# Schedule of the row-maximum units across attention pairs: start offset, turn places and the matching loops on the tensor and vector engines

A Trainium2 kernel in raw Bass, reviewed for correctness before it was run.

## The reference

~~~python
import numpy as np
import jax
import jax.numpy as jnp
def _softmax(x, axis=-1):
    return jax.nn.softmax(x, axis=axis)
def _gelu(x):
    return jax.nn.gelu(x, approximate=True)
def _silu(x):
    return jax.nn.silu(x)
def _sigmoid(x):
    return jax.nn.sigmoid(x)
def _layernorm(x, axis=-1, eps=1e-05):
    m = jnp.mean(x, axis=axis, keepdims=True)
    v = jnp.var(x, axis=axis, keepdims=True)
    return (x - m) / jnp.sqrt(v + eps)
def _scatter_add(tgt, idx, src, axis=0):
    return tgt.at[idx].add(src)
def _segment_sum(src, seg, n):
    return jax.ops.segment_sum(src, seg, n)
kernel_name = 'mk_macaron_d1_jaxref_r8_d86179'
def setup_inputs(seed: int=0):
    np.random.seed(seed)
    _w = jnp.asarray
    def _L0_attn_setup():
        import jax, jax.numpy as jnp
        import numpy as np
        import math
        D_MODEL, D_C, D_R, NH = (128, 128, 32, 16)
        HD = D_MODEL // NH
        B, T = (2, 256)
        def _rope_tables(T, d_R):
            inv_freq = 1.0 / 10000.0 ** (jnp.arange(0, d_R, 2, dtype=jnp.float32) / d_R)
            t = jnp.arange(T, dtype=jnp.float32)
            freqs = jnp.outer(t, inv_freq)
            return (jnp.cos(freqs), jnp.sin(freqs))
        def _rotary_apply(x, cos, sin):
            d = x.shape[-1]
            x1, x2 = (x[..., :d // 2], x[..., d // 2:])
            return jnp.concatenate([x1 * cos - x2 * sin, x2 * cos + x1 * sin], axis=-1)
        key = jax.random.key(seed)
        ks = jax.random.split(key, 8)
        s = lambda fan_in: 1.0 / math.sqrt(fan_in)
        return {'x': jax.random.normal(ks[0], (B, T, D_MODEL), jnp.float32), 'W_kv_down': jax.random.normal(ks[1], (D_MODEL, D_C), jnp.float32) * s(D_MODEL), 'W_k_up': jax.random.normal(ks[2], (D_C, D_MODEL), jnp.float32) * s(D_C), 'W_v_up': jax.random.normal(ks[3], (D_C, D_MODEL), jnp.float32) * s(D_C), 'W_q': jax.random.normal(ks[4], (D_MODEL, D_MODEL), jnp.float32) * s(D_MODEL), 'W_q_rope': jax.random.normal(ks[5], (D_MODEL, D_R), jnp.float32) * s(D_MODEL), 'W_k_rope': jax.random.normal(ks[6], (D_C, D_R), jnp.float32) * s(D_C), 'W_o': jax.random.normal(ks[7], (D_MODEL, D_MODEL), jnp.float32) * s(D_MODEL)}
    _L0_attn_in = _L0_attn_setup()
    def _L0_ffn_setup():
        import jax, jax.numpy as jnp
        import numpy as np
        TOP_K = 8
        NUM_EXPERTS = 32
        CAPACITY = 128
        key = jax.random.key(seed)
        k1, k2, k3, k4 = jax.random.split(key, 4)
        B, S, H, E, F = (2, 128, 128, NUM_EXPERTS, 96)
        return {'hidden_states': jax.random.normal(k1, (B, S, H), dtype=jnp.float32), 'gate_weight': jax.random.normal(k2, (E, H), dtype=jnp.float32) * 0.02, 'gate_up_proj': jax.random.normal(k3, (E, 2 * F, H), dtype=jnp.float32) * 0.02, 'down_proj': jax.random.normal(k4, (E, H, F), dtype=jnp.float32) * 0.02}
    _L0_ffn_in = _L0_ffn_setup()
    _d = {'L0_attn_x': _L0_attn_in['x'], 'L0_attn_W_kv_down': _L0_attn_in['W_kv_down'], 'L0_attn_W_k_up': _L0_attn_in['W_k_up'], 'L0_attn_W_v_up': _L0_attn_in['W_v_up'], 'L0_attn_W_q': _L0_attn_in['W_q'], 'L0_attn_W_q_rope': _L0_attn_in['W_q_rope'], 'L0_attn_W_k_rope': _L0_attn_in['W_k_rope'], 'L0_attn_W_o': _L0_attn_in['W_o'], 'L0_ffn_gate_weight': _L0_ffn_in['gate_weight'], 'L0_ffn_gate_up_proj': _L0_ffn_in['gate_up_proj'], 'L0_ffn_down_proj': _L0_ffn_in['down_proj']}
    _x0 = _d['L0_attn_x']
    _d['L0_attn_x'] = jax.random.normal(jax.random.fold_in(jax.random.key(seed), 1), (2, 1024, 128), dtype=_x0.dtype)
    del _x0
    return _d
def reference(L0_attn_x, L0_attn_W_kv_down, L0_attn_W_k_up, L0_attn_W_v_up, L0_attn_W_q, L0_attn_W_q_rope, L0_attn_W_k_rope, L0_attn_W_o, L0_ffn_gate_weight, L0_ffn_gate_up_proj, L0_ffn_down_proj):
    def _L0_attn_ref(x, W_kv_down, W_k_up, W_v_up, W_q, W_q_rope, W_k_rope, W_o):
        import jax, jax.numpy as jnp
        import numpy as np
        import math
        D_MODEL, D_C, D_R, NH = (128, 128, 32, 16)
        HD = D_MODEL // NH
        B, T = (2, 256)
        def _rope_tables(T, d_R):
            inv_freq = 1.0 / 10000.0 ** (jnp.arange(0, d_R, 2, dtype=jnp.float32) / d_R)
            t = jnp.arange(T, dtype=jnp.float32)
            freqs = jnp.outer(t, inv_freq)
            return (jnp.cos(freqs), jnp.sin(freqs))
        def _rotary_apply(x, cos, sin):
            d = x.shape[-1]
            x1, x2 = (x[..., :d // 2], x[..., d // 2:])
            return jnp.concatenate([x1 * cos - x2 * sin, x2 * cos + x1 * sin], axis=-1)
        Bb, Tt, _ = x.shape
        cos, sin = _rope_tables(Tt, D_R)
        cos = cos[None]
        sin = sin[None]
        c_kv = x @ W_kv_down
        k_rope = _rotary_apply(c_kv @ W_k_rope, cos, sin)
        k = (c_kv @ W_k_up).reshape(Bb, Tt, NH, HD)
        v = (c_kv @ W_v_up).reshape(Bb, Tt, NH, HD)
        q = (x @ W_q).reshape(Bb, Tt, NH, HD)
        q_rope = _rotary_apply(x @ W_q_rope, cos, sin)
        scale = math.sqrt(HD + D_R)
        scores = jnp.einsum('bqhd,bkhd->bhqk', q, k)
        scores = scores + jnp.einsum('bqr,bkr->bqk', q_rope, k_rope)[:, None]
        scores = scores / scale
        causal = jnp.triu(jnp.ones((Tt, Tt), dtype=bool), k=1)
        scores = jnp.where(causal[None, None], -jnp.inf, scores)
        w = jax.nn.softmax(scores, axis=-1)
        attn = jnp.einsum('bhqk,bkhd->bqhd', w, v).reshape(Bb, Tt, D_MODEL)
        return attn @ W_o
    def _L0_ffn_ref(hidden_states, gate_weight, gate_up_proj, down_proj):
        import jax, jax.numpy as jnp
        import numpy as np
        TOP_K = 8
        NUM_EXPERTS = 32
        CAPACITY = 128
        B, S, H = hidden_states.shape
        E = gate_weight.shape[0]
        N = B * S
        x = hidden_states.reshape(N, H)
        logits = x @ gate_weight.T
        probs = jax.nn.softmax(logits.astype(jnp.float32), axis=-1)
        topw, topi = jax.lax.top_k(probs, TOP_K)
        topw = topw / topw.sum(-1, keepdims=True)
        topw = topw.astype(x.dtype)
        flat_e = topi.reshape(-1)
        flat_w = topw.reshape(-1)
        flat_x = jnp.repeat(x, TOP_K, axis=0)
        oh = jax.nn.one_hot(flat_e, E, dtype=jnp.int32)
        pos = (jnp.cumsum(oh, axis=0) * oh).sum(-1) - 1
        buf = jnp.zeros((E, CAPACITY, H), x.dtype).at[flat_e, pos].set(flat_x, mode='drop')
        gu = jnp.einsum('ech,efh->ecf', buf, gate_up_proj)
        gate, up = jnp.split(gu, 2, axis=-1)
        h = jax.nn.silu(gate) * up
        eo = jnp.einsum('ecf,ehf->ech', h, down_proj)
        tok_out = eo.at[flat_e, pos].get(mode='fill', fill_value=0)
        out = (tok_out * flat_w[:, None]).reshape(N, TOP_K, H).sum(1)
        return out.reshape(B, S, H)
    x = L0_attn_x
    x = x + 0.5 * _L0_ffn_ref(_layernorm(x, axis=-1), L0_ffn_gate_weight, L0_ffn_gate_up_proj, L0_ffn_down_proj)
    x = x + _L0_attn_ref(_layernorm(x, axis=-1), L0_attn_W_kv_down, L0_attn_W_k_up, L0_attn_W_v_up, L0_attn_W_q, L0_attn_W_q_rope, L0_attn_W_k_rope, L0_attn_W_o)
    x = x + 0.5 * _L0_ffn_ref(_layernorm(x, axis=-1), L0_ffn_gate_weight, L0_ffn_gate_up_proj, L0_ffn_down_proj)
    return x
_drawn_inputs = setup_inputs
def setup_inputs(seed=0):
    import zlib
    import numpy as np
    out = dict(_drawn_inputs(seed))
    spreads = {}
    factors = {'L0_ffn_gate_weight': 8.0, 'L0_ffn_gate_up_proj': 8.0, 'L0_ffn_down_proj': 8.0}
    for name, (base, spread) in spreads.items():
        noise = np.random.default_rng([zlib.crc32(name.encode()), seed]).standard_normal(out[name].shape)
        drawn = base * np.exp(spread * noise) if base else spread * noise
        out[name] = jnp.asarray(drawn.astype(out[name].dtype))
    for name, factor in factors.items():
        out[name] = (out[name] * factor).astype(out[name].dtype)
    return out
~~~

## The kernel before

This version passed the check below.

Parts that the change does not touch are left out, as marked.

~~~python
from contextlib import ExitStack
import numpy as np
import concourse.bass as bass
from concourse import mybir
F32 = mybir.dt.float32
F32R = mybir.dt.float32r
BF16 = mybir.dt.bfloat16
ALU = mybir.AluOpType
ACT = mybir.ActivationFunctionType
AX = mybir.AxisListType
P = 128
B, T, D = 2, 1024, 128
N = B * T
NT = N // P
TB = T // P
NH, HD, DR = 16, 8, 32
E, F, TOPK, CAP = 32, 96, 8, 128
CE = 4
NCH = E // CE
BANK = 512
NPAIR = NH // 2
ROPE3 = 3 * DR
NOPE3 = 3 * HD
ROWS = ROPE3 + NOPE3
VW = 32
SCALE = 1.0 / float(np.sqrt(HD + DR))
EPS = 1e-5
UNROUTED = 4096.0
MASKED = -1e30
LOWEST = -3e38
TAKEN = -1e38
NG = 4
TG = NT // NG
LEAST = CAP * E // TOPK // P + 1
NEAR = (LEAST + 1) * P
RING = 2
WRING = 4
STILL = LEAST - 2
HALFQ = T // BANK
STEPS = [(0, 0), (0, 1), (0, 2), (0, 3), (1, 0), (1, 1), (1, 2), (1, 3), (1, 7), (1, 6), (1, 5), (1, 4)]
EARLY = max(n for n, (j, i) in enumerate(STEPS) if j == 0 or i < BANK // P)
OPENS = [min(n for n, (jj, _) in enumerate(STEPS) if jj == j) for j in range(T // BANK)]
CLOSES = [max(n for n, (jj, _) in enumerate(STEPS) if jj == j) for j in range(T // BANK)]
NS = len(STEPS)
DIAG = [n for n, (j, i) in enumerate(STEPS) if i * P >= j * BANK]
UNITS = []
for jt in range(TB):
    for o in range(0, (jt + 1) * P, BANK):
        w = min(BANK, (jt + 1) * P - o)
        nq = BANK // w if BANK % w == 0 else 1
        UNITS += [(jt, o, w, q, nq) for q in range(0, 4, nq)]
EARLYU = sum(1 for u in UNITS if u[0] < BANK // P)
NU = len(UNITS)
def column(b, t):
    return (t // BANK * B + b) * BANK + t % BANK
def turn_bank(n, i):
    return WBANK[i] if n == 2 and i < RING else i % RING
def piece(c):
    return slice(column(c // HALFQ, c % HALFQ * BANK), column(c // HALFQ, c % HALFQ * BANK) + BANK)
SHARE = [4, 3, 2, 2, 4, 4, 4, 4, 2, 2, 3, 4]
AHEAD = SHARE[NS - 1]
LATE = OPENS[1]
TH = BANK // P
BEFORE = [AHEAD + sum(SHARE[:n]) for n in range(NS + 1)]
LATETURN, OLDOUT, EARLYTURN, NEWOUT = 0, 1, 3, CLOSES[0] + 2
MBANKS = 3
def quarter(n, k):
    return BEFORE[n] + SHARE[n] * k // 4
TURNPLACES = [quarter(n, 2) for n in (LATETURN, OLDOUT, EARLYTURN, NEWOUT)]
ROUND = NU + len(TURNPLACES)
def unit_place(m):
    return m + sum(1 for v in TURNPLACES if v <= m)
def turn_place(i):
    return TURNPLACES[i] + i
def ring_bank(place):
    return 7 - place % MBANKS
def out_bank(pair, j):
    return ring_bank(turn_place((3, 1)[j])) if pair + 1 + j < NPAIR else 5
NC = N // BANK
YORDER = (2, 3, 1, 0)
HORDER = (0, 2, 1, 3)
ORDER = ((0, 1, 2, 3), YORDER, HORDER)
TORDER = ((0, 1, 2, 3), YORDER, HORDER, HORDER)
WBANK = (6, 7, 2, 3)
LBANK = ((2, 7), (6, 7))
PBANK = ((2, 3), (6, 5))
VALUES = [4 * NC + 2 + 4 * g for g in range(NG)]
NOPES = [(0, 0), (1, 0), (0, 2), (1, 2), (0, 1), (1, 1), (0, 3), (1, 3)]
ASM = [(side, c, h) for side in range(2) for h in range(2) for c in range(N // BANK)]
ASMBANK = ((2, 3, 4, 5), (0, 6, 7, 2), (3, 4, 5, 1), (0, 6, 7, 2))
NB = 6
BYDVE = [3] + [k for k in range(N // BANK, len(ASM)) if k % 4 >= 2]
def asm_outs(k):
    return k + 1 - sum(1 for v in BYDVE if v <= k), sum(1 for v in BYDVE if v <= k)
def build(nc, x_in, w_kv_down, w_k_up, w_v_up, w_q, w_q_rope, w_k_rope, w_o,
          gate_weight, gate_up_proj, down_proj, squares, cos3, sin3, iota, tokinfo, out):
    ctx = ExitStack()
    def sb(name, shape, dt=F32, stack=None):
        return (stack or ctx).enter_context(nc.sbuf_tensor(name, shape, dt))
    def sem(name):
        return ctx.enter_context(nc.semaphore(name))
    def flat(a):
        return a.rearrange("p a b -> p (a b)")
    def flat3(a):
        return a.rearrange("p a b c -> p (a b c)")
    def raw(a):
        return a.bitcast(F32)
    with ctx:
        guT_d = nc.dram_tensor("guT_d", [NCH, P, CE * 2 * F], F32).ap()
        dnT_d = nc.dram_tensor("dnT_d", [NCH, F, CE * D], F32).ap()
        kn_d = nc.dram_tensor("kn_d", [2, NH * HD, N], F32).ap()
        qn_d = nc.dram_tensor("qn_d", [2, NH * HD, N], F32).ap()
        x = sb("x", [P, NT, D])
        xn = sb("xn", [P, NT, D])
        xnT = sb("xnT", [D, N])
        sq = sb("sq", [P, 4, P])
        ident = sq[:, 0, :]
        identb = sb("identb", [P, P], BF16)
        beforeb = sb("beforeb", [P, P], BF16)
        maskQw = sb("maskQw", [P, 2 * P], BF16)
        maskQ = maskQw[:, P:2 * P]
        onesb = sb("onesb", [P, P], BF16)
        zerosb = sb("zerosb", [P, BANK], BF16)
        gate_n = sb("gate_n", [E, D])
        gateT = sb("gateT", [D, E])
        iota_s = sb("iota_s", [P, N])
        iotab = sb("iotab", [P, P], BF16)
        tokinfo_s = sb("tokinfo_s", [P, NT, 2])
        stats = sb("stats", [P, NT, 6])
        mv = sb("mv", [P, NT, 2])
        var = sb("var", [P, NT])
        sd = sb("sd", [P, NT])
        rstd = sb("rstd", [P, NT])
        wat = sb("wat", [P, 5, D])
# ... lines 135 to 184 left out
        V = sb("V", [P, NT, NH, HD], F32, att)
# ... lines 186 to 210 left out
        ps = ctx.enter_context(nc.psum_tensor("ps", [P, 8, BANK], F32))
# ... lines 212 to 268 left out
        def _(e):
# ... lines 270 to 313 left out
            def pair_step(pair, p, half):
                stage_shift(pair + 1, 1 - p, 0)
                e.wait_ge(scores_done, pair * 2 * NS + 2 * EARLY + 2)
                stage_pair(pair + RING, p, 0)
                e.wait_ge(scores_done, (pair + 1) * 2 * NS)
                stage_pair(pair + RING, p, 1)
                stage_shift(pair + 1, 1 - p, 1)
# ... lines 321 to 328 left out
            stage_shift(0, 0, 1)
            ring_loop(e, pair_step, 0, NPAIR - RING - 1)
            for j in range(HALFQ):
                stage_shift(NPAIR - 1, 1, j)
            e.wait_ge(added, 2 * NG + RING)
            for c in range(RING, NCH):
# ... lines 335 to 342 left out
        def _(e):
# ... lines 344 to 397 left out
            def stage_values(pair, p):
                e.wait_ge(pv_done, NS * (pair + 1))
                e.tensor_copy(Vst[p][:, :, :, 0:HD], V[:, :, bass.ds(pair * 2, 2), :]).then_inc(vst_ready, 1)
            def causal(pair, p):
                for n in DIAG:
                    j, kt = STEPS[n]
                    lo = kt * P - j * BANK
                    for b in range(B):
                        e.wait_ge(probs_ready, pair * 2 * NS + 2 * n + b + 1 + RING)
                        block = probs[n % RING][:, 2 * b:2 * b + 2, lo:lo + P]
                        e.affine_select(block, block, [[0, 2], [1, P]], ALU.is_ge, zero, base=0, channel_multiplier=-1).then_inc(masked, 1)
                    if n == DIAG[3] and pair + 1 < NPAIR:
                        stage_values(pair + 1, 1 - p)
            for k, (side, c, h) in enumerate(ASM):
# ... lines 412 to 429 left out
            stage_values(0, 0)
            for pair in range(NPAIR):
                causal(pair, pair % RING)
            e.wait_ge(vst_ready, NPAIR)
            e.wait_ge(wo_done, 1)
            split(1)
        @blk.scalar
        def _(e):
# ... lines 438 to 478 left out
            def experts(k):
# ... lines 480 to 483 left out
                def step(c, p, h=0, first=False, last=False):
                    e.wait_ge(gu_done, k * NCH + c + 1 + RING)
                    e.wait_ge(silu_step, 2 * (k * NCH + c) + 1)
                    e.activation(flat(th[:, :, :]), ps[0:F, 1, :], ACT.Tanh, scale=0.5).then_inc(th_ready, 1)
                    if first and k == 0:
                        copy_weights(6)
                    if not last and not first:
                        gather_out(c + 1, 1 - p)
                    e.wait_ge(eo_done, k * NCH + c + 1 + RING)
# ... lines 493 to 510 left out
                for i, j in enumerate(YORDER):
# ... lines 512 to 515 left out
                    e.activation(yT[:, j * BANK:(j + 1) * BANK], ps[:, 4 + j, :], ACT.Copy).then_inc(yT_ready, 1)
                    if k == 0 and i == 1:
                        table_for(ACT.Sqrt)
            def copy_weights(c):
# ... lines 520 to 606 left out
            def copy_values(pair, j):
                e.wait_ge(pv_done, (pair + 2) * NS + CLOSES[j] + 1)
                e.wait_ge(o_turned, pair * 2 + j + 1)
                e.activation(oS[j][:, :], ps[:, 4, :], ACT.Copy).then_inc(oS_ready, 1)
            def pair_step(pair, p, half, first=False):
                if first:
                    e.wait_ge(nl_ready, 2 * NC)
                for n, (j, kt) in enumerate(STEPS):
                    lo = max(0, kt * P - j * BANK)
                    for b in range(B):
                        e.wait_ge(scores_done, pair * 2 * NS + 2 * n + b + 1)
                        if b == 0:
                            e.wait_ge(pv_done, (pair + 2) * NS + n + 1 - RING)
                        e.activation(probs[n % RING][:, 2 * b:2 * b + 2, lo:BANK], ps[:, 2 * b:2 * b + 2, lo:BANK],
                                     ACT.Exp, scale=SCALE).then_inc(probs_ready, 1)
                    if n == 0 and not first:
                        copy_values(pair - 1, 1)
                    if n == CLOSES[0] + 1:
                        copy_values(pair, 0)
            pair_step(0, 0, 0, first=True)
            ring_loop(e, pair_step, 1, NPAIR - 2)
            pair_step(NPAIR - 1, 1, 0)
            table_for(ACT.Sqrt)
            copy_values(NPAIR - 1, 1)
            root(2, 0)
            root(2, 1)
# ... lines 633 to 656 left out
        def _(e):
# ... lines 658 to 701 left out
            def best(k, i):
                g = ORDER[2 * k][i]
                e.wait_ge(lg_copied, k * NG + i + 1)
                for t in tiles(g):
                    e.max(t8[:, t, :], lg[:, t, :]).then_inc(top8, 1)
                e.wait_ge(top8, k * NT + (i + 1) * TG)
                for t in tiles(g):
# ... lines 709 to 721 left out
            def active(k):
                a0 = 3 * k
                e.tensor_reduce(least[:, TG:NT], pos_of(k, 1, NG)[0:1], AX.X, ALU.min).then_inc(act_step, 1)
                e.wait_ge(act_step, a0 + 1)
                e.tensor_scalar(least[:, TG:NT], least[:, TG:NT], float(CAP), None, ALU.is_lt).then_inc(act_step, 1)
                e.wait_ge(act_step, a0 + 2)
                e.tensor_reduce(nactf[:, :], least[:, TG:NT], AX.X, ALU.add).then_inc(act_step, 1)
                e.wait_ge(act_step, a0 + 3)
                e.tensor_scalar(nact[:, :], nactf[:, :], float(TG), float(LEAST), ALU.add, ALU.max).then_inc(nact_ready, 1)
            def below_best(k):
                e.wait_ge(top8, (k + 1) * NT)
# ... lines 733 to 774 left out
            def half_early():
# ... lines 776 to 782 left out
                for i in range(RING):
                    moment(2, i)
                    variance(2, i)
                normalise(NPAIR - 1, 1)
                norm(2, 0)
            def choose_second():
# ... lines 789 to 824 left out
            def experts(k):
# ... lines 826 to 849 left out
                def step(c, p):
# ... lines 851 to 862 left out
                    elif c >= 1:
                        place_far(c - 1, 1 - p)
                        place_near(c - 1, 1 - p)
                    if not last and c >= 1:
                        slots(c + 1, 1 - p)
                    if c + 2 < NCH:
# ... lines 869 to 924 left out
            norm(1, NG - 2)
            norm(1, NG - 1)
            def rotate(side):
                e.wait_ge(rope_done, side + 1)
                e.tensor_tensor(ra[side][:, :], ps[:, 4 + 2 * side, :], cs[:, 0, :], ALU.mult).then_inc(ra_ready, 1)
                if side:
                    e.wait_ge(rsum_ready, side)
                e.tensor_tensor(rb[:, :], ps[:, 5 + 2 * side, :], cs[:, 1, :], ALU.mult).then_inc(rb_ready, 1)
                e.wait_ge(ra_ready, side + 1)
                e.wait_ge(rb_ready, side + 1)
                e.tensor_tensor(ra[side][:, :], ra[side][:, :], rb[:, :], ALU.add).then_inc(rsum_ready, 1)
            def rope_low(side):
                e.wait_ge(hi_ready, side + 1)
                e.tensor_tensor(rl[side][:, :], ra[side][:, :], rh[side][:, :], ALU.subtract).then_inc(lo_ready, 1)
            def low_rest(side):
                e.wait_ge(lowh_ready, side + 1)
                e.tensor_tensor(ll[side][:, :], ps[:, side, :], lh[side][:, :], ALU.subtract).then_inc(lowl_ready, 1)
            e.wait_ge(w_stored, 32 * (NCH - RING))
            e.wait_ge(cs_in, 16 * 2 * NC)
            rotate(0)
            low_rest(0)
            rope_low(0)
            rotate(1)
            low_rest(1)
            rope_low(1)
            for k in BYDVE:
                side, c, h = ASM[k]
                e.wait_ge(asm_done, k + 1)
                e.tensor_copy((Qst, Kst)[side][0][h][0:ROWS, piece(c)], ps[0:ROWS, ASMBANK[k // NC][c], :]).then_inc(asm_dve, 1)
            def maxima(pair, first, last):
                for m in range(first, last):
                    jt, o, w, q, nq = UNITS[m]
                    s = ps[:, ring_bank(unit_place(m)), 0:nq * w]
                    to = mxh[0 if jt < TH else 1 + o // BANK][:, q:q + nq, jt % TH]
                    e.wait_ge(mscores_done, pair * NU + m + 1)
                    if nq == 1 and o + w == (jt + 1) * P:
                        if pair * NU + m >= RING:
                            e.wait_ge(mx_ready, pair * NU + m + 1)
                        e.tensor_tensor_reduce(summed[m % RING][:, 0:w], s, maskf[:, BANK - w:BANK], 1.0, LOWEST,
                                               ALU.add, ALU.max, to).then_inc(mx_ready, 1)
                    else:
                        e.tensor_reduce(to, s.rearrange("p (q k) -> p q k", k=w), AX.X, ALU.max).then_inc(mx_ready, 1)
            def shift(pair, j):
                if pair >= 1:
                    e.wait_ge(shift_in[j][(pair - 1) % RING], 32 * ((pair - 1) // RING + 1))
                e.wait_ge(mx_turned, 2 * pair + j + 2)
                e.tensor_scalar(shf[j][:, :], ps[0:4 * TH, ring_bank(turn_place((2, 0)[j])), 0:P], -1.0, None, ALU.mult).then_inc(shf_ready, 1)
            def join(pair):
                e.wait_ge(mx_ready, (pair + 1) * NU + RING)
                e.tensor_tensor(mx[:, :, :], mxh[1][:, :, :], mxh[2][:, :, :], ALU.max).then_inc(mx_joined, 1)
            def normalise(pair, j):
                u = pair * 2 + j
                e.wait_ge(o_turned, u + 3)
                o = ps[:, out_bank(pair, j), :].rearrange("p (t s c) -> p t s c", t=4, s=4)
                e.wait_ge(attn_ready, u + 2)
                e.reciprocal(ord_[:, :, :], o[:, :, :, HD]).then_inc(oden_ready, 1)
                e.wait_ge(oden_ready, u + 1)
                for b in range(B):
                    dst = attn[:, b * TB + 4 * j:b * TB + 4 * j + 4, pair * 2 * HD:(pair + 1) * 2 * HD].rearrange("p t (h c) -> p t h c", h=2)
                    ins = e.tensor_tensor(dst, o[:, :, 2 * b:2 * b + 2, 0:HD],
                                          ord_[:, :, 2 * b:2 * b + 2].unsqueeze(3).broadcast_to([P, 4, 2, HD]), ALU.mult)
                ins.then_inc(attn_ready, 1)
            def attend(pair, first=False, last=False):
                late, old, early, new = TURNPLACES
                if last:
                    shift(pair, 1)
                    normalise(pair - 1, 1)
                    normalise(pair, 0)
                    half_early()
                    return
                maxima(pair + 1, AHEAD, late)
                shift(pair, 1)
                maxima(pair + 1, late, old)
                if not first:
                    normalise(pair - 1, 1)
                maxima(pair + 1, old, early)
                shift(pair + 1, 0)
                maxima(pair + 1, early, new)
                normalise(pair, 0)
                maxima(pair + 1, new, NU)
                join(pair + 1)
                if pair + 2 < NPAIR:
                    maxima(pair + 2, 0, AHEAD)
            e.wait_ge(mask_const, 2)
            maxima(0, 0, TURNPLACES[2])
            shift(0, 0)
            maxima(0, TURNPLACES[2], NU)
            join(0)
            maxima(1, 0, AHEAD)
            for pair in range(NPAIR):
                attend(pair, first=pair == 0, last=pair == NPAIR - 1)
            route(1)
            experts(1)
            for g in range(NG):
                add(2, g)
        @blk.tensor
        def _(e):
            e.sem_inc(gu_done, RING)
            e.sem_inc(eo_done, RING)
            e.sem_inc(combined, 2 * CE)
            e.sem_inc(mx_ready, RING)
            e.sem_inc(probs_ready, RING)
            e.sem_inc(pv_done, 2 * NS)
            e.sem_inc(oS_ready, 2)
            e.sem_inc(o_turned, 2)
            def idle_work(bank, times):
                for _ in range(times):
                    e.matmul(ps[:, bank, :], zerosb[:, 0:P], zerosb[:, :], start=True, stop=True, skip_group_check=True)
            def turn(n, i, src, idle=0):
                g = TORDER[n][i]
                e.wait_ge(xnT_ready, n * NG + i + 1)
                idle_work(turn_bank(n, i), idle)
                if n != 2:
                    e.wait_ge(xn_ready, (n - n // 3) * NT + (i + 1) * TG)
                for q in range(TG):
                    ins = e.transpose(ps[:, turn_bank(n, i), q * P:(q + 1) * P], src[:, g * TG + q, :], ident)
                ins.then_inc(turned, 1)
            def logits(k, i, idle=1):
                g = ORDER[2 * k][i]
                if i >= RING:
                    e.wait_ge(lg_copied, k * NG + i - RING + 1)
                idle_work(LBANK[k][i % RING], idle)
                e.wait_ge(xnT_ready, 3 * k * NG + i + 1 + RING)
                for t in range(g * TG, (g + 1) * TG):
                    ins = e.matmul(ps[:, LBANK[k][i % RING], t * E:(t + 1) * E], xnT[:, t * P:(t + 1) * P], gateT[:, :], start=True, stop=True)
                ins.then_inc(logits_done, 1)
            def turn_weights(c, idle=1):
                e.wait_ge(w_copied, 2 * c + 1)
                idle_work(4, idle)
                e.wait_ge(nat_in[c % WRING], 32 * (c // WRING + 1))
                for q in range(2 * CE):
                    ins = e.transpose(ps[:, 4 + q // CE, (q % CE) * F:(q % CE + 1) * F], wgn[c % WRING][:, q, :], ident[0:F, 0:F])
                ins.then_inc(gu_turned, 1)
                e.wait_ge(w_copied, 2 * c + 2)
                for q in range(CE):
                    ins = e.transpose(ps[0:F, 6, q * D:(q + 1) * D], wdn[c % WRING][:, q, :], ident)
                ins.then_inc(w_turned, 1)
            def positions(k, i):
                g = ORDER[2 * k][i]
                e.wait_ge(routed, k * NG + i + 1)
                own, rest = PBANK[k]
                if g == 0:
                    e.wait_ge(lg_copied, k * NG + 3)
                    e.matmul(ps[:, own, 0:TG * E], beforeb[:, :], flat(maskb[:, 0:TG, :]), start=True, stop=False, skip_group_check=True)
                    for t in range(TG - 1):
                        ins = e.matmul(ps[:, own, (t + 1) * E:TG * E].rearrange("p (t e) -> p t e", e=E), onesb[:, :],
                                       maskb[:, t:t + 1, :].broadcast_to([P, TG - 1 - t, E]), start=False, stop=t == TG - 2, skip_group_check=True)
                    ins.then_inc(pos_done, 1)
                    e.matmul(ps[:, rest, TG * E:], zerosb[:, 0:P], zerosb[:, TG * E:], start=True, stop=False, skip_group_check=True)
                else:
                    e.matmul(ps[:, rest, g * TG * E:(g + 1) * TG * E], beforeb[:, :], flat(maskb[:, g * TG:(g + 1) * TG, :]), start=False, stop=False, skip_group_check=True)
                for t in range(g * TG, (g + 1) * TG):
                    to = max(t + 1, TG)
                    if to < NT:
                        ins = e.matmul(ps[:, rest, to * E:].rearrange("p (t e) -> p t e", e=E), onesb[:, :],
                                       maskb[:, t:t + 1, :].broadcast_to([P, NT - to, E]), start=False, stop=t == NT - 2, skip_group_check=True)
                if g == NG - 1:
                    ins.then_inc(pos_done, 1)
            def experts(k):
# ... lines 1084 to 1086 left out
                def index(c, p, t, first=False, last=False):
                    for q in range(CE):
                        ins = e.matmul(ps[:, 3, q * 8:q * 8 + 5], onehot[p][:, bass.ds(t, 1), q, :].rearrange("p o c -> p (o c)"),
                                       info[:, :, bass.ds(t, 1), c * CE + q].rearrange("p w a -> p (w a)"),
                                       start=first and q == 0, stop=last, skip_group_check=True)
                    if last:
                        ins.then_inc(indexed, 1)
                def gather_tile(c, p, t, with_index, first=False, last=False):
                    for part in range(3):
                        ins = e.matmul(ps[:, 0, :], xp[:, bass.ds(t, 1), part, :].rearrange("p o d -> p (o d)"),
                                       onehot[p][:, bass.ds(t, 1), :, :].rearrange("p o e c -> p (o e c)"),
                                       start=first and part == 0, stop=last and part == 2, skip_group_check=True)
                    if last:
                        ins.then_inc(gathered, 1)
# ... lines 1101 to 1131 left out
                def close(p):
# ... lines 1133 to 1135 left out
                    for q in range(CE):
                        e.wait_ge(eol_ready, 2 * ((k + 1) * NCH + 1) - (q < 2))
                        e.wait_ge(placed, ((k + 1) * NCH - 1 + RING) * CE + q + 1)
                        for w in (eoh, eol):
                            ins = e.matmul(ps[:, 5, 0:NEAR - BANK], w[p][:, q, :], place[q][:, BANK:NEAR], start=False,
                                           stop=q == CE - 1 and w is eol, skip_group_check=True)
                    ins.then_inc(y_closed, 1)
                    turn_sums(1)
                    for q in range(CE):
                        for w in (eoh, eol):
                            ins = e.matmul(ps[:, 4, :], w[p][:, q, :], place[q][:, 0:BANK], start=False,
                                           stop=q == CE - 1 and w is eol, skip_group_check=True)
                        ins.then_inc(combined, 1)
                    for i in range(2, NG):
# ... lines 1150 to 1316 left out
            def beside(m):
                if m % 2 == 0 and m // 2 < 2 * NC:
                    nope(m // 2)
                if m in VALUES:
# ... lines 1321 to 1331 left out
            def bank_free(pair, place):
# ... lines 1333 to 1335 left out
                if pair < 0:
                    by_act, by_dve = asm_outs(len(ASM) - 1)
                    e.wait_ge(asm_act, by_act)
                    e.wait_ge(asm_dve, by_dve)
                elif place == turns[0] and pair >= 1:
                    e.wait_ge(shf_ready, 2 * pair + 1)
                elif place == turns[1] and pair >= 2:
                    e.wait_ge(attn_ready, 2 * pair)
                elif place == turns[2]:
                    e.wait_ge(shf_ready, 2 * pair + 2)
                elif place == turns[3] and pair >= 1:
                    e.wait_ge(attn_ready, 2 * pair + 1)
                elif place in turns:
                    bank_free(pair, place - MBANKS)
                else:
                    e.wait_ge(mx_ready, pair * NU + place - sum(1 for v in turns if v < place) + 1 + RING)
            def maxima(pair, first, last, with_values=False):
                p, half = pair % RING, pair // RING
                for m in range(first, last):
                    jt, o, w, q0, nq = UNITS[m]
                    if m == 0 and pair == 1:
                        e.wait_ge(rope_copied, 4 * NC)
                    if m == 0:
                        e.wait_ge(stage_in[0][p], 128 * (half + 1))
                    elif m == EARLYU:
                        e.wait_ge(stage_in[1][p], 128 * (half + 1))
                    bank = ring_bank(unit_place(m))
                    bank_free(pair, unit_place(m) - MBANKS)
                    covered = nq > 1
                    if covered:
                        e.matmul(ps[:, bank, :].rearrange("p (q k) -> p q k", k=w), identb[:, :],
                                 maskQw[:, 2 * P - w:2 * P].unsqueeze(1).broadcast_to([P, nq, w]), start=True, stop=False, skip_group_check=True)
                    for i in range(nq):
                        h, b = (q0 + i) // B, (q0 + i) % B
                        ins = e.matmul(ps[:, bank, i * w:(i + 1) * w], Qst[p][h][0:ROWS, column(b, jt * P):column(b, jt * P) + P],
                                       Kst[p][h][0:ROWS, column(b, o):column(b, o) + w], start=not covered,
                                       stop=True, skip_group_check=True)
                    ins.then_inc(mscores_done, 1)
                    if with_values:
                        beside(m)
            def turn_maxima(pair, j):
                place = turn_place((2, 0)[j])
                if j == 0:
                    e.wait_ge(mx_ready, pair * NU + EARLYU + RING)
                    bank_free(pair, place - MBANKS)
                else:
                    e.wait_ge(mx_joined, pair + 1)
                    if pair + 1 < NPAIR:
                        bank_free(pair + 1, place - MBANKS)
                e.transpose(ps[0:4 * TH, ring_bank(place), 0:P], (mxh[0], mx)[j][:, :, :].rearrange("p q t -> p (q t)"), ident).then_inc(mx_turned, 1)
            def scores(pair, n, unit=None):
                p = pair % RING
                j, kt = STEPS[n]
                lo = max(0, kt * P - j * BANK)
                for b in range(B):
                    e.wait_ge(probs_ready, pair * 2 * NS + 2 * n + b + 1)
                    for h in range(2):
                        ins = e.matmul(ps[:, 2 * b + h, lo:BANK], Kst[p][h][0:ROWS + 1, column(b, kt * P):column(b, kt * P) + P],
                                       Qst[p][h][0:ROWS + 1, column(b, j * BANK) + lo:column(b, j * BANK) + BANK],
                                       start=True, stop=True, skip_group_check=True)
                        if h == 1:
                            ins.then_inc(scores_done, 1)
                    if unit:
                        unit(n - 1, b)
            maxima(0, 0, TURNPLACES[2], with_values=True)
            turn_maxima(0, 0)
            maxima(0, TURNPLACES[2], NU - 4, with_values=True)
            e.wait_ge(v_ready, NG)
            e.wait_ge(ones_in, 16 * 2 * RING)
            e.wait_ge(shift_in[0][0], 32)
            scores(0, 0)
            maxima(0, NU - 4, NU)
            maxima(1, 0, AHEAD)
            e.wait_ge(vst_const, 2 * RING)
            def turn_out(pair, j):
                u = pair * 2 + j
                e.wait_ge(oS_ready, u + 1 + 2)
                if pair + 1 + j < NPAIR:
                    bank_free(pair + 1 + j, turn_place((3, 1)[j]) - MBANKS)
                else:
                    e.wait_ge(shf_ready, 2 * NPAIR + 1)
                    e.wait_ge(attn_ready, u + 2)
                for q in range(4):
                    ins = e.transpose(ps[:, out_bank(pair, j), q * P:(q + 1) * P], oS[j][:, q * P:(q + 1) * P], ident)
                ins.then_inc(o_turned, 1)
            def project_out(i):
                g = HORDER[i]
                e.wait_ge(xnT_ready, 2 * NG + i + 1 + RING)
                for t in range(g * TG, (g + 1) * TG):
                    ins = e.matmul(ps[:, WBANK[i], (t - g * TG) * D:(t - g * TG + 1) * D], xnT[:, t * P:(t + 1) * P], wat[:, 4, :], start=True, stop=True)
                ins.then_inc(wo_done, 1)
            def pair_step(pair, first=False, last=False):
                p, half = pair % RING, pair // RING
                e.wait_ge(vst_ready, pair + 1)
                def unit(n, k):
                    a, b = quarter(n, k), quarter(n, k + 1)
                    if not last:
                        maxima(pair + 1, a, min(b, NU))
                    if pair + 2 < NPAIR and b > NU:
                        maxima(pair + 2, max(a, NU) - NU, b - NU)
                def weighted(n):
                    j, kt = STEPS[n]
                    lo = max(0, kt * P - j * BANK)
                    e.wait_ge(probs_ready, pair * 2 * NS + 2 * n + 2 + RING)
                    if n in DIAG:
                        e.wait_ge(masked, pair * B * len(DIAG) + B * (DIAG.index(n) + 1))
                    if n == OPENS[j]:
                        e.wait_ge(oS_ready, pair * 2 + j + 2)
                    for q in range(4):
                        b, h = q // 2, q % 2
                        ins = e.matmul(ps[VW * q:VW * (q + 1), 4, lo:BANK], Vst[p][:, b * TB + kt, h, :], probs[n % RING][:, q, lo:BANK],
                                       start=(n == OPENS[j]), stop=(n == CLOSES[j]), skip_group_check=True)
                        if q == 3:
                            ins.then_inc(pv_done, 1)
                for n in range(NS):
                    if n + 1 == LATE:
                        e.wait_ge(shift_in[1][p], 32 * (half + 1))
                    if n + 1 < NS:
                        scores(pair, n + 1, unit)
                    elif not last:
                        e.wait_ge(shift_in[0][1 - p], 32 * (half + p + 1))
                        scores(pair + 1, 0)
                        unit(n, 0)
                        unit(n, 1)
                    if last and n == NS - 3:
                        e.wait_ge(attn_ready, 2 * NPAIR + 1)
                        for i in range(RING):
                            turn(2, i, attn)
                    if last and n == NS - 2:
                        for i in range(RING):
                            project_out(i)
                    weighted(n)
                    if n == LATETURN:
                        turn_maxima(pair, 1)
                    if n == OLDOUT and not first:
                        turn_out(pair - 1, 1)
                    if n == EARLYTURN and not last:
                        turn_maxima(pair + 1, 0)
                    if n == NEWOUT:
                        turn_out(pair, 0)
                    unit(n, 2)
                    unit(n, 3)
            for pair in range(NPAIR):
                pair_step(pair, first=pair == 0, last=pair == NPAIR - 1)
            idle_work(0, 6)
            turn_out(NPAIR - 1, 1)
            idle_work(1, 2)
            e.wait_ge(attn_ready, 2 * NPAIR + 2)
            for i in range(RING, NG):
                turn(2, i, attn)
            for i in range(RING, NG):
                project_out(i)
            turn(3, 0, xn, 2)
            turn(3, 1, xn, 2)
            logits(1, 0, 1)
            logits(1, 1, 1)
            turn(3, 2, xn, 4)
            turn(3, 3, xn, 12)
            logits(1, 2, 2)
            logits(1, 3, 1)
            positions(1, 0)
            positions(1, 1)
            idle_work(0, 2)
            positions(1, 2)
            idle_work(0, 4)
            positions(1, 3)
            idle_work(0, 8)
            experts(1)
_INS = ['L0_attn_x', 'L0_attn_W_kv_down', 'L0_attn_W_k_up', 'L0_attn_W_v_up', 'L0_attn_W_q', 'L0_attn_W_q_rope',
        'L0_attn_W_k_rope', 'L0_attn_W_o', 'L0_ffn_gate_weight', 'L0_ffn_gate_up_proj', 'L0_ffn_down_proj']
def constants():
# ... lines 1507 to 1513 left out
    return {
        "squares": squares.astype(np.float32),
        "cos3": np.tile(np.concatenate([c, c]), (3, 1)).astype(np.float32),
        "sin3": np.tile(np.concatenate([-s, s]), (3, 1)).astype(np.float32),
# ... lines 1518 to 1520 left out
def kernel(**inputs):
# ... lines 1522 to 1526 left out
    for name, a in {**given, **constants()}.items():
        arrays[f"in_{name}"] = a
        args.append(nc.dram_tensor(f"in_{name}", a.shape, mybir.dt.from_np(a.dtype), kind="ExternalInput").ap())
    args.append(nc.dram_tensor("out_0", (B, T, D), F32, kind="ExternalOutput").ap())
# ... lines 1531 to 1534 left out
~~~

## The change

The row maxima of the next pair are computed in units slipped between the score and value matmuls of the current pair. The old schedule ran four units (`AHEAD`) into the pair after that. This version drops the head start, so each `pair_step` issues exactly the 38 units of `pair + 1`, from `quarter(0, 0) = 0` to `quarter(11, 4) = 38`. The four turn places are still derived from the same step quarters, and both engines read them from the same table, so the loops become simpler and stay matched.

~~~diff
--- before.py
+++ after.py
@@ -57,12 +57,11 @@
     return WBANK[i] if n == 2 and i < RING else i % RING
 def piece(c):
     return slice(column(c // HALFQ, c % HALFQ * BANK), column(c // HALFQ, c % HALFQ * BANK) + BANK)
 SHARE = [4, 3, 2, 2, 4, 4, 4, 4, 2, 2, 3, 4]
-AHEAD = SHARE[NS - 1]
 LATE = OPENS[1]
 TH = BANK // P
-BEFORE = [AHEAD + sum(SHARE[:n]) for n in range(NS + 1)]
+BEFORE = [sum(SHARE[:n]) for n in range(NS + 1)]
 LATETURN, OLDOUT, EARLYTURN, NEWOUT = 0, 1, 3, CLOSES[0] + 2
 MBANKS = 3
 def quarter(n, k):
     return BEFORE[n] + SHARE[n] * k // 4
@@ -991,9 +990,9 @@
                     normalise(pair - 1, 1)
                     normalise(pair, 0)
                     half_early()
                     return
-                maxima(pair + 1, AHEAD, late)
+                maxima(pair + 1, 0, late)
                 shift(pair, 1)
                 maxima(pair + 1, late, old)
                 if not first:
                     normalise(pair - 1, 1)
@@ -1002,16 +1001,13 @@
                 maxima(pair + 1, early, new)
                 normalise(pair, 0)
                 maxima(pair + 1, new, NU)
                 join(pair + 1)
-                if pair + 2 < NPAIR:
-                    maxima(pair + 2, 0, AHEAD)
             e.wait_ge(mask_const, 2)
             maxima(0, 0, TURNPLACES[2])
             shift(0, 0)
             maxima(0, TURNPLACES[2], NU)
             join(0)
-            maxima(1, 0, AHEAD)
             for pair in range(NPAIR):
                 attend(pair, first=pair == 0, last=pair == NPAIR - 1)
             route(1)
             experts(1)
@@ -1404,9 +1400,8 @@
             e.wait_ge(ones_in, 16 * 2 * RING)
             e.wait_ge(shift_in[0][0], 32)
             scores(0, 0)
             maxima(0, NU - 4, NU)
-            maxima(1, 0, AHEAD)
             e.wait_ge(vst_const, 2 * RING)
             def turn_out(pair, j):
                 u = pair * 2 + j
                 e.wait_ge(oS_ready, u + 1 + 2)
@@ -1427,13 +1422,10 @@
             def pair_step(pair, first=False, last=False):
                 p, half = pair % RING, pair // RING
                 e.wait_ge(vst_ready, pair + 1)
                 def unit(n, k):
-                    a, b = quarter(n, k), quarter(n, k + 1)
                     if not last:
-                        maxima(pair + 1, a, min(b, NU))
-                    if pair + 2 < NPAIR and b > NU:
-                        maxima(pair + 2, max(a, NU) - NU, b - NU)
+                        maxima(pair + 1, quarter(n, k), quarter(n, k + 1))
                 def weighted(n):
                     j, kt = STEPS[n]
                     lo = max(0, kt * P - j * BANK)
                     e.wait_ge(probs_ready, pair * 2 * NS + 2 * n + 2 + RING)
~~~

## The check

The check is the build for the chip, then a run in the instruction-level simulator with its race detector on. The run must end, and the outputs must be finite and agree with the reference within bounds. The ways it can end:

A. it passes
B. a data race: two accesses to the same memory (SBUF, PSUM or DRAM) that nothing orders, a PSUM bank conflict among them
C. a semaphore race: a wait that different increments can meet, or an increment or clear that is not ordered with a wait and can change what the wait sees
D. deadlock or hang: instructions wait on each other for ever, whether the build finds the cycle, the simulator stops, or the run times out
E. NaN or inf turns up in an output or on the way
F. wrong values: finite, but they differ from the reference by more than the check allows
G. a read of memory that was never written or still holds another tile's data, or an access out of bounds
H. the build refuses the kernel: no space, an operand or instruction that the hardware rules do not allow, or a check of the builder such as low-precision accumulation
I. the chip stops the program with an error

## The review, before the run

**Schedule numbers.** `UNITS` holds 1 + 2 + 4 + 4 units for jt = 0..3, so `EARLYU = 11`. The later tiles add 5 + 6 + 8 + 8, so `NU = 38`. `SHARE` sums to 38, so removing `AHEAD` still covers each unit once.
- `BEFORE` was 4, 8, 11, 13, 15, 19, ... and is now 0, 4, 7, 9, 11, 15, ...
- `TURNPLACES` was [6, 9, 14, 21] and is now [2, 5, 10, 17].

**Early turn (least trusted).** `turn_maxima(pair, 0)` transposes `mxh[0]`, which units 0..10 fill. It guards this with `e.wait_ge(mx_ready, pair * NU + EARLYU + RING)`. That wait can only be met if at least 11 units of the pair were issued first. Before the change 14 had been issued. Now `TURNPLACES[2]` is 9 + 2*2//4 = 10, one short.

Trace of pair 0 on the tensor engine:
- `maxima(0, 0, TURNPLACES[2], with_values=True)` issues units 0..9, so `mscores_done` reaches 10.
- `turn_maxima(0, 0)` then waits for `mx_ready` >= 0 + 11 + 2 = 13.
- `mx_ready` starts from `e.sem_inc(mx_ready, RING)`, which is 2, and gains one per unit reduced. Ten units give 12.

Trace on the vector engine:
- `maxima(0, 0, TURNPLACES[2])` reduces units 0..9.
- `shift(0, 0)` then waits on `mx_turned`, which the blocked transpose would raise.
- Even if that wait passed, the next `maxima(0, TURNPLACES[2], NU)` needs `mscores_done` >= 11. Only unit 10 gives that, and it stands after the blocked wait in the tensor queue.

Each engine therefore waits on the other. The missing unit is jt = 3, q = 3.

**Can another increment supply the thirteenth count?** Part of the code is left out, but every visible use agrees that `mx_ready` equals `RING` plus the units finished. `join` waits for `(pair + 1) * NU + RING`. The `summed` ring waits for `pair * NU + m + 1`, which frees unit m - 2. The ordinary branch of `bank_free` uses the same offset. A stray extra count would have broken those guards in the version that passed.

**Same fault in the loop.** At `n == EARLYTURN`, `turn_maxima(pair + 1, 0)` runs after `unit(3, 1)`, when 10 units of `pair + 1` are out. Pair 0 already stops before the loop.

**Bank ring.** `ROUND` is 38 + 4 = 42, a multiple of `MBANKS`, so banks 7, 6, 5 stay in phase across pairs. Turn places become 2, 6, 12, 20. Units 0..9 of pair 0 take places 0, 1, 3, 4, 5, 7..11. Each reuse goes through `bank_free`, so no PSUM conflict appears before the stop.

**Late turn and outputs.** `turn_maxima(pair, 1)` at place 2 waits for `mx_joined`. The vector engine signals that in `join(pair)` before it starts `maxima(pair + 1, 0, late)`. `turn_out(pair - 1, 1)` falls after 5 units on both engines, and `turn_out(pair, 0)` after 17 on both. These orders match.

**Unit ranges.** `unit` covers 0..38 of `pair + 1` with no gap. The vector `attend` covers 0..late..old..early..new..NU. The removed `maxima(1, 0, AHEAD)` calls are gone from both sides, so `mscores_done` counts still agree.

**Numerics, shapes, build rules.** No dtype or tile changes. Masks, shifts and the softmax are untouched.

The Trainium skill's "Debugging Trainium Hangs" names an unsatisfiable set of semaphore waits as a cause of a kernel-level hang. This is one, independent of timing.

Chances: A 2, B 1, C 1, D 94, E 0, F 1, G 1, H 0, I 0.

Forecast: D

## The result

The version deadlocked.

~~~text
DeadlockException: Deadlock detected!
simulate(): machine quiescent with 8 timeline(s) still parked — deadlock:
  core 0 I-1013: parked on SemWait { wait: SyncWait { sync_type: semaphore, id: 184, ant_name: Some("nope_done"), wait_mode: sem_ge_imm, wait_value: Some(6), wait_reg: None }, receive_overhead_ns: 4 }
  core 0 I-134: parked on SemWait { wait: SyncWait { sync_type: semaphore, id: 229, ant_name: Some("shf_ready"), wait_mode: sem_ge_imm, wait_value: Some(2), wait_reg: None }, receive_overhead_ns: 0 }
  core 0 I-3116: parked on SemWait { wait: SyncWait { sync_type: semaphore, id: 228, ant_name: Some("mx_turned"), wait_mode: sem_ge_imm, wait_value: Some(2), wait_reg: None }, receive_overhead_ns: 7 }
  core 0 I-3118: parked on DeviceAcquire { device: Engine { engine: DVE, component: WAIT_STAGE }, role: OTHER, parts: DeviceParts { mask: 65535, mode: 0 } }
  core 0 I-463: parked on SemWait { wait: SyncWait { sync_type: semaphore, id: 187, ant_name: Some("nw_ready"), wait_mode: sem_ge_imm, wait_value: Some(6), wait_reg: None }, receive_overhead_ns: 35 }
  core 0 I-465: parked on DeviceAcquire { device: Engine { engine: Pool, component: WAIT_STAGE }, role: OTHER, parts: DeviceParts { mask: 65535, mode: 0 } }
  core 0 I-467: parked on DeviceAcquire { device: Engine { engine: Pool, component: WAIT_STAGE }, role: OTHER, parts: DeviceParts { mask: 65535, mode: 0 } }
  core 0 I-7622: parked on SemWait { wait: SyncWait { sync_type: semaphore, id: 226, ant_name: Some("mx_ready"), wait_mode: sem_ge_imm, wait_value: Some(13), wait_reg: None }, receive_overhead_ns: 12 }
  Core 0: PE waits for DVE, DVE waits for PE.
  The program has branches, so an instruction said to be still to come may never run.
  Core 0: PE is stuck at I-7622 (EventSemaphore, just before kernel.py:1381): mx_ready (Sem226) is 12 and must be >= 13. DVE I-12064 (ISA, kernel.py:962) would add 1, but comes 3 instructions after I-3116, where DVE is stuck; 293 more instructions would add to it.
  Core 0: DVE is stuck at I-3116 (TensorScalarPtr, kernel.py:970): mx_turned (Sem228) is 1 and must be >= 2. PE I-7623 (Matmult, kernel.py:1381) would add 1, but comes 1 instruction after I-7622, where PE is stuck; 15 more instructions would add to it.
  Core 0: PL is stuck at I-463 (TensorCopy, kernel.py:424): nw_ready (Sem187) is 5 and must be >= 6. ACT I-1014 (Activation, kernel.py:589) would add 1, but comes 1 instruction after I-1013, where ACT is stuck; 2 more instructions would add to it.
[cut]
~~~

## The repair

A later version passed the same check. Against the failing version:

~~~diff
--- before.py
+++ after.py
@@ -55,19 +55,19 @@
     return (t // BANK * B + b) * BANK + t % BANK
 def turn_bank(n, i):
     return WBANK[i] if n == 2 and i < RING else i % RING
 def piece(c):
     return slice(column(c // HALFQ, c % HALFQ * BANK), column(c // HALFQ, c % HALFQ * BANK) + BANK)
 SHARE = [4, 3, 2, 2, 4, 4, 4, 4, 2, 2, 3, 4]
 LATE = OPENS[1]
 TH = BANK // P
 BEFORE = [sum(SHARE[:n]) for n in range(NS + 1)]
-LATETURN, OLDOUT, EARLYTURN, NEWOUT = 0, 1, 3, CLOSES[0] + 2
+LATETURN, OLDOUT, EARLYTURN, NEWOUT = 0, 1, 4, CLOSES[0] + 2
 MBANKS = 3
 def quarter(n, k):
     return BEFORE[n] + SHARE[n] * k // 4
 TURNPLACES = [quarter(n, 2) for n in (LATETURN, OLDOUT, EARLYTURN, NEWOUT)]
 ROUND = NU + len(TURNPLACES)
 def unit_place(m):
     return m + sum(1 for v in TURNPLACES if v <= m)
 def turn_place(i):
     return TURNPLACES[i] + i
~~~

## Why

**The fault.** Two numbers that belong together are derived separately. The early turn of the maxima transposes `mxh[0]`, and its guard is fixed by the unit table: `e.wait_ge(mx_ready, pair * NU + EARLYU + RING)`. The place of that turn comes from the schedule: `TURNPLACES = [quarter(n, 2) for n in (LATETURN, OLDOUT, EARLYTURN, NEWOUT)]`. The change removed `AHEAD` from `BEFORE`, so every turn place moved four units earlier, while `EARLYU` stayed where it was.

**The arithmetic.** `UNITS` gives 1, 2, 4 and 4 units for jt 0 to 3, so `EARLYU` is 11. With `EARLYTURN` at 3, the early place was 13 + 2*2//4 = 14 before the change, and 14 units cover the 11. Afterwards it is 9 + 1 = 10, one unit short. The missing one is unit 10 (jt 3, q 3).

**Code order on the tensor engine.**
- `maxima(0, 0, TURNPLACES[2], with_values=True)` issues units 0 to 9.
- `turn_maxima(0, 0)` waits for `mx_ready` >= 0 + 11 + 2 = 13, then transposes and raises `mx_turned`.
- `maxima(0, TURNPLACES[2], NU - 4, with_values=True)` issues unit 10, after that wait.

**Code order on the vector engine.**
- `maxima(0, 0, TURNPLACES[2])` reduces units 0 to 9.
- `shift(0, 0)` waits for `mx_turned` >= 2.
- `maxima(0, TURNPLACES[2], NU)` reduces unit 10, after that wait.

`mx_ready` starts at `RING`, that is 2, and ten reductions bring it to 12. The tool reports exactly this: "mx_ready (Sem226) is 12 and must be >= 13". The tensor engine's wait needs the vector engine's next reduction. That reduction stands behind the vector engine's wait for `mx_turned`, and the transpose that raises it stands just behind the tensor engine's wait. The loop is also closed without `shift`, because unit 10's scores follow the blocked wait in the tensor engine's own stream and the reduction needs `mscores_done` >= 11.

**The other parked engines** fit as followers. `beside` calls `nope(m // 2)` at even units, so units 0 to 9 make five calls. The sixth comes with unit 10, and the wait parked on `nope_done` asks for 6. The tool then puts Pool behind `nw_ready`, which ACT would raise.

**The repair.** Its single changed line sets `EARLYTURN` to 4. The early place becomes 11 + 4*2//4 = 13, so `TURNPLACES` is [2, 5, 13, 17]. Thirteen units now stand before the turn in the tensor engine's stream and before `shift` in the vector engine's, so `mx_ready` can reach 15 and the wait for 13 is met.

The same table moves the bounds in the vector engine's `attend` and opening calls. It also moves the tensor engine's opening calls and, through `n == EARLYTURN`, the turn inside `pair_step`. Both engines therefore stay matched. This is a cure: the guard is untouched and the work it waits for now stands in front of it. The other lines of the diff are context.

**What is not settled.** The failing run stopped in the opening of pair 0. The same shortfall at `turn_maxima(pair + 1, 0)` follows from the arithmetic (10 units of `pair + 1` after `unit(3, 1)`), but that place was not reached. Where the one count already on `mx_turned` comes from is in lines left out. It does not affect the cycle.

## On a chip

A chip would hang in the same place, since no timing can supply the thirteenth count when unit 10 stands behind the wait in the tensor engine's own stream. This rests on the code and on the Trainium skill's "Debugging Trainium Hangs", which lists unsatisfiable semaphore waits as a cause of kernel hangs; no chip run is shown.

## The review in hindsight

The review named the cause and the letter. The deciding step was to recompute the turn places with real numbers and set the early one beside its guard: "Now `TURNPLACES[2]` is 9 + 2*2//4 = 10, one short." It then counted `mx_ready` to 12 against 13, the two values the tool printed.

A second step made the forecast firm. It asked whether another increment could supply the missing count, and used `join`, the `summed` ring and `bank_free` to show that the semaphore is `RING` plus finished units. It also showed that the wait blocks unit 10 on the tensor engine itself, so the cycle does not depend on `shift`. No real flaw shows in the steps the run reached.

## What to carry to other kernels

When a change shifts the origin of a schedule table, recompute every place derived from it and compare each with the fixed counts that its waits demand. For each wait, count the increments whose producing work stands before it in the waiting engine's own stream; if a needed producer stands after the wait, the kernel hangs. Two engines reading one table can keep their loop bounds matched, but that does not show that the table meets the data dependency: in this run the bounds matched and both sides stopped after ten units.
